# A change to a kernel

A Trainium2 kernel in Tile for eight cores. Each change is traced through the code before it is run; then its result is given, and at the end why.

## The inputs

From the reference program:

~~~python
kernel_name = 'mk_xattn_ffn_d2_seqx_r4_0787e5'
~~~

The reference program's inputs, by name, type and shape, before any split over the cores:

~~~text
x: bfloat16 [2, 1024, 256]
ctx_1024: bfloat16 [2, 77, 256]
L0_xattn_Wq: bfloat16 [256, 16, 64]
L0_xattn_Wk: bfloat16 [256, 16, 64]
L0_xattn_Wv: bfloat16 [256, 16, 64]
L0_xattn_scale_q: bfloat16 [64]
L0_xattn_scale_k: bfloat16 [64]
L0_xattn_Wo: bfloat16 [16, 64, 256]
L0_xattn_bo: bfloat16 [256]
L0_ffn_router_w: bfloat16 [256, 8]
L0_ffn_w_in: bfloat16 [8, 256, 256]
L0_ffn_b_in: bfloat16 [8, 256]
L0_ffn_w_out: bfloat16 [8, 256, 256]
L0_ffn_b_out: bfloat16 [8, 256]
L1_xattn_W: bfloat16 [256, 512]
L1_xattn_b: bfloat16 [256]
L1_ffn_router_w: bfloat16 [8, 256]
L1_ffn_router_b: bfloat16 [8]
L1_ffn_w1: bfloat16 [8, 1024, 256]
L1_ffn_b1: bfloat16 [8, 1024]
L1_ffn_w2: bfloat16 [8, 256, 1024]
L1_ffn_b2: bfloat16 [8, 256]
~~~

## The kernel

This version passes the check below.

~~~python
import concourse.bass as bass
import concourse.tile as tile
from concourse import mybir
BF = mybir.dt.bfloat16
F32 = mybir.dt.float32
ALU = mybir.AluOpType
ACT = mybir.ActivationFunctionType
AX = mybir.AxisListType
P = 128
NT = 2
TOK = 256
D = 256
NH = 16
DH = 64
NK = 77
E = 8
EPS_LN = 1e-5
EPS_RMS = 1e-6
GROUPS = [list(range(8))]
def input_shard_spec():
    all8 = ("core_a", "core_b", "hbm")
    return {
        "x": ("core_a", ("core_b", "hbm"), None),
        "ctx_1024": ("core_a", None, None),
        "L1_ffn_w1": (all8, None, None),
        "L1_ffn_w2": (all8, None, None),
    }
class Need:
    def __init__(self, *keys, **res):
        self.keys, self.res = keys, res
class Cost:
    def __init__(self, pe=0.0, act=0.0, dve=0.0, pool=0.0, lat=0.0, key=None, rel=None):
        self.pe, self.act, self.dve, self.pool, self.lat = pe, act, dve, pool, lat
        self.key, self.rel = key, rel or {}
class Sched:
    def __init__(self, res):
        self.streams, self.done = [], {}
        self.res = {k: [0.0] * n for k, n in res.items()}
        self.clk = dict(pe=0.0, act=0.0, dve=0.0, pool=0.0)
    def add(self, prio, gen, ready=0.0):
        self.streams.append([prio, len(self.streams), ready, gen, next(gen)])
    def ready(self, s):
        t = s[2]
        for k in s[4].keys:
            if k not in self.done:
                return None
            t = max(t, self.done[k])
        for r, n in s[4].res.items():
            free = sorted(self.res[r])
            if len(free) < n:
                return None
            t = max(t, free[n - 1])
        return t
    def run(self):
        while self.streams:
            cand = []
            for s in self.streams:
                r = self.ready(s)
                if r is not None:
                    cand.append((max(r, self.clk["pe"]), s[0], s[1], s))
            assert cand, "no stream can go on"
            now, _, _, s = min(cand, key=lambda c: c[:3])
            for r, n in s[4].res.items():
                self.res[r] = sorted(self.res[r])[n:]
            if now > self.clk["pe"] + 0.4:
                self.awake(now - self.clk["pe"] - 0.3)
            c = next(s[3])
            t = now
            if c.pe:
                t = self.clk["pe"] = now + c.pe
                t += 0.1
            for e in ("act", "dve", "pool"):
                w = getattr(c, e)
                if w:
                    t = self.clk[e] = max(t, self.clk[e]) + w
                    t += 0.06
            t += c.lat
            for r, n in c.rel.items():
                self.res[r] += [t] * n
            if c.key is not None:
                self.done[c.key] = t
            s[2] = t
            try:
                s[4] = next(s[3])
            except StopIteration:
                self.streams.remove(s)
def kernel(tc, ins, outs):
    nc = tc.nc
    from contextlib import ExitStack
    with ExitStack() as ctx:
        const = ctx.enter_context(tc.tile_pool(name="const", bufs=1))
        work = ctx.enter_context(tc.tile_pool(name="work", bufs=2))
        small = ctx.enter_context(tc.tile_pool(name="small", bufs=4))
        hpool = ctx.enter_context(tc.tile_pool(name="hpool", bufs=4))
        psum = ctx.enter_context(
            tc.tile_pool(name="psum", bufs=7, space=bass.MemoryType.PSUM)
        )
        idle = ctx.enter_context(
            tc.tile_pool(name="idle", bufs=1, space=bass.MemoryType.PSUM)
        )
        def ps(shape, dt=F32):
            return psum.tile(shape, dt, tag="ps", name="ps")
        nc.scalar.preload_act_table_set("natural_log_exp_and_others")
        ident = const.tile([P, P], BF, name="ident")
        nc.gpsimd.memset(ident[:], 1.0)
        nc.gpsimd.affine_select(
            out=ident[:], in_=ident[:], compare_op=ALU.is_equal, fill=0.0, base=0,
            pattern=[[-1, P]], channel_multiplier=1,
        )
        negh = const.tile([P, 1], F32, name="negh")
        nc.vector.memset(negh[:], -0.5)
        epsr = const.tile([P, 1], F32, name="epsr")
        nc.vector.memset(epsr[:], EPS_RMS)
        etile = const.tile([P, E], F32, name="etile")
        nc.vector.memset(etile[:], 2.718281828459045)
        ones64 = const.tile([P, P], BF, name="ones64")
        nc.vector.memset(ones64[:], 0.0)
        nc.vector.memset(ones64[0:64, 0:64], 1.0)
        nc.vector.memset(ones64[64:128, 64:128], 1.0)
        inv128 = const.tile([P, P], BF, name="inv128")
        nc.vector.memset(inv128[:], 1.0 / 128)
        onesc = const.tile([P, 1], BF, name="onesc")
        nc.vector.memset(onesc[:], 1.0)
        kTb = const.tile([P, 8, 2, NK], BF, name="kTb")
        nc.vector.memset(kTb[:], 0.0)
        v1 = const.tile([NK, NH, DH + 1], BF, name="v1")
        nc.vector.memset(v1[:, :, DH:DH + 1], 1.0)
        def load_w(name, eng, view, shape):
            t = const.tile(shape, BF, name=name)
            eng.dma_start(out=t[:], in_=view)
            return t
        def qkv_view(name):
            return ins[name][:, :, :].rearrange("(p k) h e -> p k (h e)", k=2)
        wi_v = ins["L0_ffn_w_in"][:, :, :].rearrange("e (p k) h -> p e k h", k=2)
        wo_v = ins["L0_ffn_w_out"][:, :, :].rearrange("e (p m) d -> p e m d", m=2)
        xs = load_w("xs", nc.sync, ins["x"][0, :, :].rearrange("(t p) d -> p t d", p=P), [P, NT, D])
        cs = load_w("cs", nc.scalar, ins["ctx_1024"][0, :, :], [NK, D])
        wk = load_w("wk", nc.sync, qkv_view("L0_xattn_Wk"), [P, 2, 1024])
        wq = load_w("wq", nc.scalar, qkv_view("L0_xattn_Wq"), [P, 2, 1024])
        sqk = const.tile([P, 2], BF, name="sqk")
        for i, nm in enumerate(("L0_xattn_scale_q", "L0_xattn_scale_k")):
            for hh in range(2):
                nc.sync.dma_start(
                    out=sqk[hh * 64:(hh + 1) * 64, i:i + 1],
                    in_=ins[nm][:].unsqueeze(1),
                )
        w1n = load_w(
            "w1n", nc.sync,
            ins["L1_ffn_w1"][0, :, :].rearrange("(p j) d -> p j d", j=8), [P, 8, D],
        )
        wv = load_w("wv", nc.scalar, qkv_view("L0_xattn_Wv"), [P, 2, 1024])
        w2n = load_w(
            "w2n", nc.sync,
            ins["L1_ffn_w2"][0, :, :].rearrange("(q p) h -> p q h", p=P), [P, 2, 1024],
        )
        wo = load_w(
            "wo", nc.sync,
            ins["L0_xattn_Wo"][:, :, :].rearrange("h e d -> (h e) d").rearrange("(c p) d -> p c d", p=P),
            [P, 8, D],
        )
        lw = load_w(
            "lw", nc.sync, ins["L1_xattn_W"][:, :].rearrange("(q p) d -> p q d", p=P), [P, 2, 512]
        )
        win, wout = [], []
        for q in range(2):
            win.append(load_w(f"win{q}", nc.sync, wi_v[:, 4 * q:4 * q + 4], [P, 4, 2, D]))
            wout.append(load_w(f"wout{q}", nc.sync, wo_v[:, 4 * q:4 * q + 4], [P, 4, 2, D]))
        sel = const.tile([P, 8, NK], BF, name="sel")
        nc.vector.tensor_scalar(
            out=sel[:], in0=ident[:, 0:8].unsqueeze(2).to_broadcast([P, 8, NK]),
            scalar1=-1.0, scalar2=None, op0=ALU.mult,
        )
        xnT = const.tile([P, 2, TOK], BF, name="xnT")
        cT = const.tile([P, 2, NK], BF, name="cT")
        qnT = const.tile([P, 8, TOK], BF, name="qnT")
        mts = [[const.tile([P, P], BF, name=f"mt{t}{h}") for h in range(2)] for t in range(NT)]
        for t in range(NT):
            for h in range(2):
                nc.gpsimd.memset(mts[t][h][:], 0.0)
        mT = [const.tile([P, TOK], BF, name=f"mT{h}") for h in range(2)]
        PT = const.tile([NK, 8, 2, TOK], BF, name="PT")
        x1 = const.tile([P, NT, D], F32, name="x1")
        x1T = [const.tile([P, 2, P], BF, name=f"x1T{t}") for t in range(NT)]
        x2 = const.tile([P, NT, D], F32, name="x2")
        x3 = const.tile([P, NT, D], F32, name="x3")
        x3T = const.tile([P, 2, TOK], BF, name="x3T")
        x4 = const.tile([P, NT, D], F32, name="x4")
        yb = [const.tile([P, D], BF, name=f"yb{t}") for t in range(NT)]
        binT = const.tile([P, 2, E], F32, name="binT")
        b1T = const.tile([P, 8, E], F32, name="b1T")
        rw1 = const.tile([P, 2, E], BF, name="rw1")
        lwT = const.tile([P, 4, D], BF, name="lwT")
        mb = const.tile([P, 2, P], BF, name="mb")
        sc = const.tile([P, 1], F32, name="sc")
        wsrc = [const.tile([P, 8, P], BF, name=f"wsrc{i}") for i in range(4)]
        wall = [const.tile([P, 8, 1024], BF, name=f"wall{i}") for i in range(4)]
        S = Sched(dict(ps=7, h0=4, h1=3, h2=3))
        wake = const.tile([P, 2 * P], BF, name="wake")
        nc.vector.memset(wake[:], 0.0)
        wps = idle.tile([P, 2 * P], F32, name="wps")
        def awake(us):
            for _ in range(int(us / 0.14)):
                nc.tensor.matmul(wps[:], lhsT=wake[:, 0:P], rhs=wake[:], start=True, stop=True)
        S.awake = awake
        for k, t in dict(
            x=3.2, ctx=3.4, wk=5.5, wq=7.1, sqk=7.5, w1n=9.0, wv=10.5, w2n=12.0, wo=13.5,
            lw=16.0, win0=18.0, win1=21.0, p0=28.0, p1=34.0, p2=40.0, p3=46.0,
        ).items():
            S.done[k] = t
        def layernorm(xin):
            yield Need()
            st = small.tile([P, 6], F32, name="st")
            nc.vector.bn_stats(out=st[:], in_=xin)
            mv = small.tile([P, 2], F32, name="mv")
            nc.vector.bn_aggr(out=mv[:], in_=st[:])
            ve = small.tile([P, 1], F32, name="ve")
            nc.vector.tensor_scalar_add(out=ve[:], in0=mv[:, 1:2], scalar1=EPS_LN)
            rs = small.tile([P, 1], F32, name="rs")
            nc.gpsimd.tensor_tensor(out=rs[:], in0=ve[:], in1=negh[:], op=ALU.pow)
            yield Cost(dve=0.85, pool=0.6)
            yield Need()
            xn = work.tile([P, D], BF, name="xn", bufs=3)
            nc.vector.tensor_scalar(
                out=xn[:], in0=xin, scalar1=mv[:, 0:1], scalar2=rs[:],
                op0=ALU.subtract, op1=ALU.mult,
            )
            yield Cost(dve=0.3)
            return xn
        def transpose_x(xn, dst, strided, key, rel=0):
            yield Need(ps=1)
            pt = ps([P, 2, P], BF)
            for k in range(2):
                src = xn[:].rearrange("p (a k) -> p k a", k=2)[:, k] if strided else xn[:, k * P:(k + 1) * P]
                nc.tensor.transpose(pt[:, k, :], src, ident[:])
            nc.vector.tensor_copy(out=dst, in_=pt[:])
            yield Cost(pe=0.12, dve=0.2, rel=dict(ps=1 + rel), key=key)
        small_in = {}
        def s_load():
            yield Need("xnT0", "xnT1")
            bob = load_w("bob", nc.gpsimd, ins["L0_xattn_bo"][:].partition_broadcast(P), [P, D])
            rw0 = load_w(
                "rw0", nc.gpsimd,
                ins["L0_ffn_router_w"][:, :].rearrange("(p k) e -> p k e", k=2), [P, 2, E],
            )
            binr = load_w("binr", nc.gpsimd, ins["L0_ffn_b_in"][:, :], [E, D])
            bout = load_w("bout", nc.gpsimd, ins["L0_ffn_b_out"][:, :], [E, D])
            rw1r = load_w("rw1r", nc.gpsimd, ins["L1_ffn_router_w"][:, :], [E, D])
            b1r = load_w("b1r", nc.gpsimd, ins["L1_ffn_b1"][:, :], [E, 1024])
            b2r = load_w("b2r", nc.gpsimd, ins["L1_ffn_b2"][:, :], [E, D])
            lbb = load_w("lbb", nc.gpsimd, ins["L1_xattn_b"][:].partition_broadcast(P), [P, D])
            rb1 = load_w("rb1", nc.gpsimd, ins["L1_ffn_router_b"][:].partition_broadcast(P), [P, E])
            small_in.update(bob=bob, rw0=rw0, binr=binr, bout=bout, rw1r=rw1r, b1r=b1r, b2r=b2r, lbb=lbb, rb1=rb1)
            yield Cost(pool=9.0, key="smalls")
        def s_x(t):
            yield Need("x")
            yield Cost()
            xn = yield from layernorm(xs[:, t, :])
            yield from transpose_x(xn, xnT[:, :, t * P:(t + 1) * P], True, f"xnT{t}")
        def s_c():
            yield Need("ctx", ps=1)
            pt = ps([P, 2, 80], BF)
            for k in range(2):
                nc.tensor.transpose(
                    pt[:, k, 0:NK], cs[:].rearrange("n (a k) -> n k a", k=2)[:, k], ident[0:NK, 0:NK]
                )
            nc.vector.tensor_copy(out=cT[:], in_=pt[:, :, 0:NK])
            yield Cost(pe=0.12, dve=0.15, rel=dict(ps=1), key="cT")
            yield Need("smalls", ps=1)
            mp = ps([P, 2])
            for k in range(2):
                nc.tensor.matmul(
                    mp[:, k:k + 1], lhsT=cs[:, k * P:(k + 1) * P], rhs=onesc[0:NK, :], start=True, stop=True
                )
            nc.vector.tensor_scalar(
                out=mb[:], in0=mp[:].unsqueeze(2).to_broadcast([P, 2, P]), scalar1=1.0 / NK, scalar2=None,
                op0=ALU.mult,
            )
            yield Cost(pe=0.1, dve=0.4, rel=dict(ps=1), key="mb")
        def s_sc():
            yield Need("sqk")
            nc.vector.scalar_tensor_tensor(
                out=sc[:], in0=sqk[:, 0:1], scalar=0.125, in1=sqk[:, 1:2], op0=ALU.mult, op1=ALU.mult
            )
            yield Cost(dve=0.1, key="sc")
        def inv_rms(src, shape):
            n = shape[1] * shape[2]
            sq = work.tile(shape, BF, name="sq")
            nc.scalar.activation(out=sq[:], in_=src, func=ACT.Square)
            return sq
        def inv_rms2(sq, shape):
            sp = ps(shape)
            nc.tensor.matmul(sp[:], lhsT=ones64[:], rhs=sq[:], start=True, stop=True)
            ln = work.tile(shape, F32, name="ln")
            nc.scalar.activation(out=ln[:], in_=sp[:], func=ACT.Ln, scale=1.0 / DH, bias=epsr[:])
            rr = work.tile(shape, F32, name="rr")
            nc.scalar.activation(out=rr[:], in_=ln[:], func=ACT.Exp, scale=-0.5)
            return rr
        def s_q(b):
            yield Need("xnT0", "xnT1", "wq", ps=2)
            qp = ps([P, 2, TOK])
            for i in range(2):
                c = 2 * b + i
                for k in range(2):
                    nc.tensor.matmul(
                        qp[:, i, :], lhsT=wq[:, k, c * P:(c + 1) * P], rhs=xnT[:, k, :],
                        start=(k == 0), stop=(k == 1),
                    )
            sq = inv_rms(qp[:], [P, 2, TOK])
            yield Cost(pe=0.43, act=0.5)
            yield Need()
            rr = inv_rms2(sq, [P, 2, TOK])
            nc.vector.tensor_tensor(out=qnT[:, 2 * b:2 * b + 2], in0=qp[:], in1=rr[:], op=ALU.mult)
            yield Cost(pe=0.21, act=1.05, dve=0.6, rel=dict(ps=2), key=f"q{b}")
        def s_k(b):
            yield Need("cT", "wk", ps=2)
            kp = ps([P, 4, NK])
            for i in range(4):
                c = 4 * b + i
                for k in range(2):
                    nc.tensor.matmul(
                        kp[:, i, :], lhsT=wk[:, k, c * P:(c + 1) * P], rhs=cT[:, k, :],
                        start=(k == 0), stop=(k == 1),
                    )
            sq = inv_rms(kp[:], [P, 4, NK])
            yield Cost(pe=0.35, act=0.4)
            yield Need("sc")
            rr = inv_rms2(sq, [P, 4, NK])
            for hh in range(2):
                pr = slice(hh * 64, hh * 64 + 64)
                nc.vector.scalar_tensor_tensor(
                    out=kTb[pr, 4 * b:4 * b + 4, hh, :], in0=kp[pr], scalar=sc[pr], in1=rr[pr],
                    op0=ALU.mult, op1=ALU.mult,
                )
            yield Cost(pe=0.13, act=0.8, dve=0.8, rel=dict(ps=2), key=f"k{b}")
        def s_v(b):
            yield Need("cT", "wv", ps=1)
            vp = ps([NK, 512])
            for k in range(2):
                nc.tensor.matmul(
                    vp[:], lhsT=cT[:, k, :], rhs=wv[:, k, b * 512:(b + 1) * 512],
                    start=(k == 0), stop=(k == 1),
                )
            nc.scalar.copy(
                out=v1[:, 8 * b:8 * b + 8, 0:DH], in_=vp[:].rearrange("n (h e) -> n h e", e=DH)
            )
            yield Cost(pe=0.43, act=0.5, rel=dict(ps=1), key=f"v{b}")
        def s_max(t, b):
            yield Need(f"q{b}", f"k{b // 2}", ps=1)
            sp = ps([P, 2, 2, NK])
            for i in range(2):
                c = 2 * b + i
                nc.tensor.matmul(
                    sp[:, i], lhsT=qnT[:, c, t * P:(t + 1) * P], rhs=kTb[:, c], start=True, stop=True,
                )
            nc.vector.reduce_max(
                out=mts[t][b // 2][:, 4 * (b % 2):4 * (b % 2) + 4],
                in_=sp[:].rearrange("p i j n -> p (i j) n"), axis=AX.X,
            )
            yield Cost(pe=0.14, dve=0.42, rel=dict(ps=1), key=f"m{t}{b}")
        def s_mT(t, h):
            yield Need(f"m{t}{2 * h}", f"m{t}{2 * h + 1}", ps=1)
            pt = ps([P, P], BF)
            nc.tensor.transpose(pt[:], mts[t][h][:], ident[:])
            nc.vector.tensor_copy(out=mT[h][:, t * P:(t + 1) * P], in_=pt[:])
            yield Cost(pe=0.06, dve=0.15, rel=dict(ps=1), key=f"mT{t}{h}")
        def s_p(c):
            h = c // 4
            yield Need(f"mT0{h}", f"mT1{h}", ps=1)
            sp = ps([NK, 2, TOK])
            for j in range(2):
                nc.tensor.matmul(sp[:, j, :], lhsT=kTb[:, c, j, :], rhs=qnT[:, c, :], start=True, stop=False)
                nc.tensor.matmul(
                    sp[:, j, :], lhsT=sel[:, 2 * (c % 4) + j, :], rhs=mT[h][:], start=False, stop=True
                )
            nc.scalar.activation(out=PT[:, c], in_=sp[:], func=ACT.Exp)
            if c == 7:
                dummy = small.tile([1, 1], F32, name="dummy")
                nc.scalar.activation(out=dummy[:], in_=PT[0:1, 7, 1, 0:1], func=ACT.Gelu_apprx_tanh)
            yield Cost(pe=0.43, act=0.5 if c < 7 else 2.0, rel=dict(ps=1), key=f"P{c}")
        def s_o(t):
            on = work.tile([P, NH, DH], BF, name="on")
            for hl in (range(0, 6), range(6, 12), range(12, 16)):
                n = len(hl)
                yield Need(*[f"P{c}" for c in range(hl[0] // 2, hl[-1] // 2 + 1)], "v0", "v1", ps=1)
                op = ps([P, n, DH + 1])
                for i, h in enumerate(hl):
                    nc.tensor.matmul(
                        op[:, i, :], lhsT=PT[:, h // 2, h % 2, t * P:(t + 1) * P], rhs=v1[:, h, :],
                        start=True, stop=True,
                    )
                rz = small.tile([P, 6], F32, name="rz")
                nc.vector.reciprocal(out=rz[:, 0:n], in_=op[:, :, DH])
                nc.vector.tensor_tensor(
                    out=on[:, hl[0]:hl[0] + n, :], in0=op[:, :, 0:DH],
                    in1=rz[:, 0:n].unsqueeze(2).to_broadcast([P, n, DH]), op=ALU.mult,
                )
                yield Cost(pe=0.04 * n, dve=0.2 + 0.07 * n, rel=dict(ps=1), lat=-0.6)
            oT = work.tile([P, 8, P], BF, name="oT")
            onf = on[:].rearrange("p h e -> p (h e)")
            for g in range(2):
                yield Need(ps=1)
                pt = ps([P, 4, P], BF)
                for c in range(4):
                    nc.tensor.transpose(pt[:, c, :], onf[:, (4 * g + c) * P:(4 * g + c + 1) * P], ident[:])
                if g == 0:
                    nc.vector.tensor_copy(out=oT[:, 0:4], in_=pt[:])
                    yield Cost(pe=0.22, dve=0.35, rel=dict(ps=1), lat=-0.3)
                else:
                    nc.scalar.copy(out=oT[:, 4:8], in_=pt[:])
                    yield Cost(pe=0.22, act=0.5, rel=dict(ps=1))
            yield Need("wo", "smalls", ps=1)
            ap_ = ps([P, D])
            nc.tensor.matmul(ap_[:], lhsT=ident[:], rhs=xs[:, t, :], start=True, stop=False)
            nc.tensor.matmul(ap_[:], lhsT=inv128[:], rhs=small_in["bob"][:], start=False, stop=False)
            for c in range(8):
                nc.tensor.matmul(ap_[:], lhsT=oT[:, c, :], rhs=wo[:, c, :], start=False, stop=(c == 7))
            nc.scalar.copy(out=x1[:, t, :], in_=ap_[:])
            yield Cost(pe=1.07, lat=0.05)
            xn = yield from layernorm(ap_[:])
            yield from transpose_x(xn, x1T[t][:], True, f"x1T{t}", rel=1)
        def s_route(t, xkey, xT, rw, rbias, name, brow, addto):
            yield Need(xkey, "smalls", "bT", ps=1)
            rw, brow = small_in.get(rw, rw1), small_in[brow]
            rbias = small_in.get(rbias)
            lp = ps([P, E])
            for k in range(2):
                nc.tensor.matmul(lp[:], lhsT=xT[:, k, :], rhs=rw[:, k, :], start=(k == 0), stop=(k == 1))
            lg = small.tile([P, E], F32, name="lg")
            if rbias is None:
                nc.vector.tensor_copy(out=lg[:], in_=lp[:])
            else:
                nc.vector.tensor_tensor(out=lg[:], in0=lp[:], in1=rbias[:], op=ALU.add)
            mx = small.tile([P, 8], F32, name="mx")
            nc.vector.max(out=mx[:], in_=lg[:])
            df = small.tile([P, E], F32, name="df")
            nc.vector.tensor_scalar(out=df[:], in0=lg[:], scalar1=mx[:, 0:1], scalar2=None, op0=ALU.subtract)
            pe = small.tile([P, E], F32, name="pe")
            nc.gpsimd.tensor_tensor(out=pe[:], in0=etile[:], in1=df[:], op=ALU.pow)
            yield Cost(pe=0.06, dve=0.5, pool=1.65, lat=0.1, rel=dict(ps=1))
            yield Need()
            sm = small.tile([P, 1], F32, name="sm")
            nc.vector.reduce_sum(out=sm[:], in_=pe[:], axis=AX.X)
            gm = small.tile([P, E], F32, name="gm")
            nc.vector.scalar_tensor_tensor(
                out=gm[:], in0=lg[:], scalar=mx[:, 1:2], in1=pe[:], op0=ALU.is_ge, op1=ALU.mult
            )
            rs = small.tile([P, 1], F32, name="rsm")
            nc.vector.reciprocal(out=rs[:], in_=sm[:])
            gate = small.tile([P, E], F32, name="gate")
            nc.vector.tensor_scalar(out=gate[:], in0=gm[:], scalar1=rs[:], scalar2=None, op0=ALU.mult)
            gates[name] = gate
            gb = small.tile([P, E], BF, name="gb")
            nc.vector.tensor_copy(out=gb[:], in_=gate[:])
            yield Cost(dve=0.6, key=name)
            yield Need(ps=1)
            pt = ps([E, P], BF)
            nc.tensor.transpose(pt[:], gb[:], ident[:])
            gT = small.tile([E, P], BF, name="gT")
            nc.vector.tensor_copy(out=gT[:], in_=pt[:])
            yield Cost(pe=0.06, dve=0.15, rel=dict(ps=1))
            yield Need(ps=1)
            bp = ps([P, D])
            nc.tensor.matmul(bp[:], lhsT=gT[:], rhs=brow[:], start=True, stop=True)
            key = addto(t, bp[:], None)
            yield Cost(pe=0.11, dve=0.4, rel=dict(ps=1), key=key)
        gates = {}
        count = {}
        def adder(name, base, acc, total, final):
            def add(t, src, scalar):
                n = count[name, t] = count.get((name, t), 0) + 1
                out = acc[:, t, :] if n < total or final is None else final[t][:]
                in1 = (base if n == 1 else acc)[:, t, :]
                if scalar is None:
                    nc.vector.tensor_tensor(out=out, in0=src, in1=in1, op=ALU.add)
                else:
                    nc.vector.scalar_tensor_tensor(
                        out=out, in0=src, scalar=scalar, in1=in1, op0=ALU.mult, op1=ALU.add
                    )
                return f"{name}{t}" if n == total else None
            return add
        add0 = adder("x2", x1, x2, 9, None)
        add1 = adder("y", x3, x4, 17, yb)
        def s_f0(t, e):
            yield Need(f"x1T{t}", "bT", f"win{e // 4}", ps=1, h0=1)
            wi = win[e // 4][:, e % 4]
            hp = ps([P, 2, P])
            for m in range(2):
                for k in range(2):
                    nc.tensor.matmul(
                        hp[:, m, :], lhsT=wi[:, k].rearrange("p (a m) -> p m a", m=2)[:, m],
                        rhs=x1T[t][:, k, :], start=(k == 0), stop=(k == 1),
                    )
            hT = hpool.tile([P, 2, P], BF, name="hT0")
            for m in range(2):
                nc.scalar.activation(
                    out=hT[:, m, :], in_=hp[:, m, :], func=ACT.Gelu_apprx_tanh, bias=binT[:, m, e:e + 1]
                )
            yield Cost(pe=0.22, act=0.51, rel=dict(ps=1))
            yield Need(f"g0{t}", ps=1)
            yp = ps([P, D])
            for m in range(2):
                nc.tensor.matmul(
                    yp[:], lhsT=hT[:, m, :], rhs=wout[e // 4][:, e % 4, m, :],
                    start=(m == 0), stop=(m == 1),
                )
            key = add0(t, yp[:], gates[f"g0{t}"][:, e:e + 1])
            yield Cost(pe=0.22, dve=0.4, rel=dict(ps=1, h0=1), key=key)
        def s_l1(t):
            yield Need("lwT", "mb", f"x2{t}", ps=2)
            lp = ps([P, D])
            for k in range(2):
                nc.tensor.matmul(lp[:], lhsT=mb[:, k, :], rhs=lwT[:, 2 + k, :], start=(k == 0), stop=False)
            nc.tensor.matmul(lp[:], lhsT=inv128[:], rhs=small_in["lbb"][:], start=False, stop=False)
            yield Cost(pe=0.33, lat=-0.4)
            xn = yield from layernorm(x2[:, t, :])
            x2T = work.tile([P, 2, P], BF, name="x2T")
            yield Need()
            pt = ps([P, 2, P], BF)
            for k in range(2):
                nc.tensor.transpose(pt[:, k, :], xn[:, k * P:(k + 1) * P], ident[:])
            nc.vector.tensor_copy(out=x2T[:], in_=pt[:])
            yield Cost(pe=0.12, dve=0.2, rel=dict(ps=1))
            yield Need()
            for k in range(2):
                nc.tensor.matmul(lp[:], lhsT=x2T[:, k, :], rhs=lwT[:, k, :], start=False, stop=(k == 1))
            nc.vector.tensor_tensor(out=x3[:, t, :], in0=lp[:], in1=x2[:, t, :], op=ALU.add)
            yield Cost(pe=0.22, dve=0.4, rel=dict(ps=1))
            xn = yield from layernorm(x3[:, t, :])
            yield from transpose_x(xn, x3T[:, :, t * P:(t + 1) * P], False, f"x3T{t}")
        def s_f1(half, e, ts):
            n = len(ts) * P
            tag = f"h{len(ts)}"
            tok = slice(ts[0] * P, ts[0] * P + n)
            per = 512 // n
            w1v = wall[2 * half][:, e].rearrange("p (k i h) -> p k i h", k=2, i=4)
            w2v_ = wall[2 * half + 1][:, e].rearrange("p (i d) -> p i d", i=4)
            yield Need(*[f"x3T{t}" for t in ts], f"p{2 * half}", "bT", ps=4 // per, **{tag: 1})
            hT = hpool.tile([P, 4, n], BF, name="hT1", tag=tag, bufs=3)
            for g in range(4 // per):
                hp = ps([P, per, n])
                for i in range(per):
                    j = g * per + i
                    for k in range(2):
                        nc.tensor.matmul(
                            hp[:, i, :], lhsT=w1v[:, k, j, :], rhs=x3T[:, k, tok],
                            start=(k == 0), stop=(k == 1),
                        )
                for i in range(per):
                    j = g * per + i
                    nc.scalar.activation(
                        out=hT[:, j, :], in_=hp[:, i, :], func=ACT.Gelu_apprx_tanh,
                        bias=b1T[:, 4 * half + j, e:e + 1],
                    )
            yield Cost(
                pe=8 * 0.0004167 * n, act=4 * (0.358 if n == 256 else 0.251),
                lat=-0.4 if n == 256 else 0, rel=dict(ps=4 // per),
            )
            for ti, t in enumerate(ts):
                yield Need(f"g1{t}", f"p{2 * half + 1}", ps=1)
                yp = ps([P, D])
                for j in range(4):
                    nc.tensor.matmul(
                        yp[:], lhsT=hT[:, j, ti * P:(ti + 1) * P], rhs=w2v_[:, j, :],
                        start=(j == 0), stop=(j == 3),
                    )
                key = add1(t, yp[:], gates[f"g1{t}"][:, e:e + 1])
                rel = dict(ps=1)
                lat = -0.56
                if ti == len(ts) - 1:
                    rel[tag] = 1
                    lat = 0
                yield Cost(pe=0.43, dve=0.4, lat=lat, rel=rel, key=key)
        def s_w1(half):
            yield Need("w1n", ps=1)
            pt = ps([P, 2, 4, P], BF)
            for k in range(2):
                for i in range(4):
                    nc.tensor.transpose(pt[:, k, i, :], w1n[:, 4 * half + i, k * P:(k + 1) * P], ident[:])
            nc.vector.tensor_copy(out=wsrc[2 * half][:], in_=pt[:].rearrange("p k i h -> p (k i) h"))
            yield Cost(pe=0.44, dve=0.6, rel=dict(ps=1), key=f"ws{2 * half}")
        def s_w2(half):
            w2v = w2n[:].rearrange("p q (a j) -> p q j a", j=8)
            yield Need("w2n", ps=1)
            pt = ps([P, 4, 2, P], BF)
            for i in range(4):
                for q in range(2):
                    nc.tensor.transpose(pt[:, i, q, :], w2v[:, q, 4 * half + i], ident[:])
            nc.vector.tensor_copy(out=wsrc[2 * half + 1][:], in_=pt[:].rearrange("p i q h -> p (i q) h"))
            yield Cost(pe=0.44, dve=0.6, rel=dict(ps=1), key=f"ws{2 * half + 1}")
        def s_bc():
            yield Need("ws0", "ws1", "ws2", "ws3")
            with tc.collective(
                replica_groups=GROUPS, shared_outs=[w[:] for w in wall], sems=4
            ) as cc:
                incs = []
                for i in range(4):
                    incs.append(cc.remote_dma_broadcast_einops(
                        wall[i][:], wsrc[i][:].rearrange("p a b -> p (a b)"),
                        remote_sem=cc.sems[i], repeat="R p f -> S p R f",
                    ))
                for i in range(4):
                    cc.wait_inc(cc.sems[i], incs[i], acquire=[wall[i][:]])
            yield Cost()
        def s_small():
            yield Need("smalls", ps=1)
            pt = ps([P, 12, E], BF)
            for m in range(2):
                nc.tensor.transpose(
                    pt[:, m, :], small_in["binr"][:].rearrange("e (a m) -> e m a", m=2)[:, m], ident[0:E, 0:E]
                )
            for j in range(8):
                nc.tensor.transpose(
                    pt[:, 2 + j, :], small_in["b1r"][:].rearrange("e (a j) -> e j a", j=8)[:, j], ident[0:E, 0:E]
                )
            for k in range(2):
                nc.tensor.transpose(pt[:, 10 + k, :], small_in["rw1r"][:, k * P:(k + 1) * P], ident[0:E, 0:E])
            nc.vector.tensor_copy(out=binT[:], in_=pt[:, 0:2])
            nc.vector.tensor_copy(out=b1T[:], in_=pt[:, 2:10])
            nc.vector.tensor_copy(out=rw1[:], in_=pt[:, 10:12])
            yield Cost(pe=0.4, dve=0.4, rel=dict(ps=1), key="bT")
        def s_lw():
            yield Need("lw", ps=1)
            pt = ps([P, 4, 2, P], BF)
            for kk in range(4):
                for q in range(2):
                    nc.tensor.transpose(pt[:, kk, q, :], lw[:, q, kk * P:(kk + 1) * P], ident[:])
            nc.vector.tensor_copy(out=lwT[:], in_=pt[:].rearrange("p a q e -> p a (q e)"))
            yield Cost(pe=0.44, dve=0.6, rel=dict(ps=1), key="lwT")
        for t in range(NT):
            S.add(0, s_x(t))
        S.add(1, s_c())
        S.add(1, s_sc())
        S.add(0.5, s_load())
        for b in range(2):
            S.add(2, s_k(b))
        for b in range(4):
            S.add(3 + b * 0.1, s_q(b))
            for t in range(NT):
                S.add(4 + b * 0.1, s_max(t, b))
        for h in range(2):
            for t in range(NT):
                S.add(2.5, s_mT(t, h))
        for c in range(8):
            S.add(5 + 0.1 * c, s_p(c))
        for b in range(2):
            S.add(4.5, s_v(b))
        for half in range(2):
            S.add(2.2, s_w1(half))
            S.add(2.2, s_w2(half))
        S.add(2.2, s_bc())
        S.add(7, s_small())
        S.add(7.5, s_lw())
        for t in range(NT):
            S.add(6 + 0.5 * t, s_o(t))
            S.add(10 + t, s_route(t, f"x1T{t}", x1T[t], "rw0", None, f"g0{t}", "bout", add0))
            for e in range(E):
                S.add(20 + 10 * t + e, s_f0(t, e))
            S.add(12 + t, s_l1(t))
            S.add(14 + t, s_route(t, f"x3T{t}", x3T[:, :, t * P:(t + 1) * P], "rw1", "rb1", f"g1{t}", "b2r", add1))
        units = (
            [(0, e, [0]) for e in range(6)]
            + [(0, e, [0, 1]) for e in range(6, 8)]
            + [(0, e, [1]) for e in range(4)]
            + [(1, e, [0, 1]) for e in range(8)]
            + [(0, e, [1]) for e in range(4, 6)]
        )
        for i, u in enumerate(units):
            S.add(50 + i, s_f1(*u))
        ET = mybir.EngineType
        with tc.manual_schedule(engines={ET.PE, ET.Activation, ET.DVE, ET.Pool}):
            S.run()
        ov = outs[0][:, :, :].rearrange("b s d -> (b s) d").rearrange("(r t p) d -> t p r d", t=NT, p=P)
        ev = [const.tile([P, 8, D], BF, name=f"ev{t}", tag=("wq", "wk")[t]) for t in range(NT)]
        with tc.collective(
            replica_groups=GROUPS, shared_outs=[e_[:] for e_ in ev], sems=2
        ) as cc:
            incs = []
            for t in range(NT):
                incs.append(cc.remote_dma_broadcast_einops(
                    ev[t][:], yb[t][:], remote_sem=cc.sems[t], repeat="R p f -> S p R f"
                ))
            for t in range(NT):
                cc.wait_inc(cc.sems[t], incs[t], acquire=[ev[t][:]])
        for t in range(NT):
            nc.sync.dma_start(out=ov[t], in_=ev[t][:])
~~~

## The check

Each version is built for the chip and then run in the instruction-level simulator with its race detector on. The run must end, and the outputs must be finite and agree with the reference within bounds. A version can fail by a data race, a semaphore race, a deadlock, NaN or inf, wrong values, a read of memory that it has not written, or a refusal by the build. The simulator fills memory that was never written with NaN and refuses most reads of bytes that still belong to an earlier tile. Tile gives a tile its slot at its first write; tiles of one tag take their slots in the order in which the code first writes them, while other ready work may be reordered; a deadlock over slots is found when the kernel is built.

## Change 1, to the kernel above

~~~diff
--- before.py
+++ after.py
@@ -64,6 +64,7 @@
                 self.res[r] = sorted(self.res[r])[n:]
             if now > self.clk["pe"] + 0.4:
                 self.awake(now - self.clk["pe"] - 0.3)
+                self.clk["pe"] = now - 0.3
             c = next(s[3])
             t = now
             if c.pe:
@@ -101,6 +102,8 @@
         def ps(shape, dt=F32):
             return psum.tile(shape, dt, tag="ps", name="ps")
         nc.scalar.preload_act_table_set("natural_log_exp_and_others")
+        wake = const.tile([P, 2 * P], BF, name="wake")
+        nc.vector.memset(wake[:], 0.0)
         ident = const.tile([P, P], BF, name="ident")
         nc.gpsimd.memset(ident[:], 1.0)
         nc.gpsimd.affine_select(
@@ -195,16 +198,14 @@
         wsrc = [const.tile([P, 8, P], BF, name=f"wsrc{i}") for i in range(4)]
         wall = [const.tile([P, 8, 1024], BF, name=f"wall{i}") for i in range(4)]
         S = Sched(dict(ps=7, h0=4, h1=3, h2=3))
-        wake = const.tile([P, 2 * P], BF, name="wake")
-        nc.vector.memset(wake[:], 0.0)
         wps = idle.tile([P, 2 * P], F32, name="wps")
         def awake(us):
-            for _ in range(int(us / 0.14)):
+            for _ in range(int(us / 0.22)):
                 nc.tensor.matmul(wps[:], lhsT=wake[:, 0:P], rhs=wake[:], start=True, stop=True)
         S.awake = awake
         for k, t in dict(
-            x=3.2, ctx=3.4, wk=5.5, wq=7.1, sqk=7.5, w1n=9.0, wv=10.5, w2n=12.0, wo=13.5,
-            lw=16.0, win0=18.0, win1=21.0, p0=28.0, p1=34.0, p2=40.0, p3=46.0,
+            x=2.3, ctx=2.5, wk=4.3, wq=5.9, sqk=7.6, wv=7.5, w1n=9.1, w2n=10.7, wo=12.6,
+            lw=13.4, win0=17.0, win1=20.0, p0=26.0, p1=32.0, p2=38.0, p3=44.0,
         ).items():
             S.done[k] = t
         def layernorm(xin):
~~~

### Trace

1. The hunks in order.
 - Hunk 1, `Sched.run`: after `self.awake(...)`, `self.clk["pe"] = now - 0.3` is added; only Python floats change.
 - Hunk 2: `wake` (`[P, 2*P]` BF, pool `const`) and its VectorE memset move to just after `preload_act_table_set`.
 - Hunk 3: the old `wake` lines go; the divisor in `awake` becomes 0.22; the `S.done` estimates change. No tile shape, tag or semaphore changes.

2. Name and first write of `wake`. The closure `awake` reads `wake[:, 0:P]` and `wake[:]`; the name is bound in the same function `kernel`, earlier than before. The write `nc.vector.memset(wake[:], 0.0)` covers all 256 columns and precedes `S.run()`. No other `wake` binding follows; `awake` is a different name. The RAW edge to TensorE is tracked by Tile. Closed by that memset.

3. Space. The tile is moved, not added: 512 bytes per partition either way, bufs=1, tag `wake`. The sum is unchanged.

4. Do all keys still exist? Old keys: x, ctx, wk, wq, sqk, w1n, wv, w2n, wo, lw, win0, win1, p0..p3, sixteen. New: x, ctx, wk, wq, sqk, wv, w1n, w2n, wo, lw, win0, win1, p0..p3, also sixteen. `Need("wv")` and the rest still resolve, so `ready` returns no extra None.

5. Does the clock line disturb the model? `now` is `max(r, clk["pe"])`, so inside the branch `now - 0.3 > clk["pe"] + 0.1`; the clock only rises. If the step has `c.pe`, the clock becomes `now + c.pe`, overwriting it. If not, later candidates may start from `now - 0.3` instead of the older clock. A later candidate with smaller `r` gets at least `now - 0.3`. No assertion depends on this.
 First trip: the clock is 0, and `s_load` waits for xnT0. `s_x(0)` has `Need("x")` at 2.3, gap 2.3 > 0.4, so `awake(2.0)` emits int(9.09)=9 matmuls and the clock goes to 2.0. `s_x(1)` then has `now` 2.3, gap 0.3, so no second burst. In the old form both would have emitted. Fewer idle matmuls, all on `wps`.

6. Are the idle matmuls legal? `wps` is `[128, 256]` F32, 1 KiB in one bank, pool `idle` bufs=1, with seven banks for `ps`: eight total. Each has start=True and stop=True, and nobody reads `wps`. Repeated writes come from TensorE alone, in program order, as the Trainium skill's PSUM page says of matmuls. No sharing with another tile, so `first_mm` clears only that bank.

7. Could the changed order deadlock over PSUM slots? Resources still count: `Need(ps=n)` takes n from a list of seven, and `c.rel` returns them. The time values alone moved. `s_q` takes 2 and allocates `qp` and then `sp` in a later step; `s_k` likewise, with `Need("sc")` between. The hazard is a deferred allocation, `sp`, that finds every slot held by a still-open tile.
 With slots taken from a free pool, open tiles never exceed seven, since the reservation covers `sp` before it is allocated. Each release is emitted after the last reader of that tile in the code: `s_q` releases after `tensor_tensor` on `qp` and `rr`. In `s_l1`, `ps=2` covers `lp` and `pt`, released one each. In `s_o`, `ap_` is held through layernorm, and transpose_x releases 1+1. `s_f1` with n=256 takes 2 and allocates two `hp`. Balanced on any order.

8. Could a hold-and-wait stop the Python loop? A stream holding ps across a yield next asks for: `s_k` "sc" (from sqk, no ps), `s_o` transposes (one more ps while holding `ap_`), others none. Two `s_o` hold at most two; `s_l1` holds at most two each and then asks nothing until releasing. `s_q`/`s_k` continuations need no ps. Progress remains, so the assert stays silent.

9. Non-PSUM rings. `sq` in `work` has bufs=2: several `s_q`/`s_k` streams may put out their first half before another's second half. Could three `sq` tiles open at once block? With ps=2 each out of seven, three streams can hold `qp` together. The third `sq` write on ScalarE would wait for the ones' matmul, emitted later; `ln` on ScalarE for the first stream comes behind the third Square, but the `sp` matmul of the first is on TensorE, and would be behind the third's `qp` matmuls only, which need no `sq`. The release of `sq` follows that matmul on PE, so ScalarE proceeds. No cycle.

10. `xn` bufs=3 and `small` bufs=4: `mv`, `rs` live across one yield with at most a few layernorms open (two t's per stage). `gate` tiles: names g00, g01, g10, g11 are four tiles, four slots. `gT`, `on`, `oT`, `x2T` have one per t, two slots. `hT0` four by h0=4; `hT1` tags three by h1, h2=3. These bounds do not depend on times.

11. Collective `s_bc` emission: needs ws0..ws3, whose estimates shift by about 1 us; the sends still depend on the `wsrc` copies and `wait_inc` acquires each `wall[i]`. The p-key consumers: could an `s_f1` be emitted before `s_bc`? It needs x3T, late after many stages, with p0=26; `s_bc` is ready near w2n 10.7 plus its copies, at priority 2.2. So the write of `wall` precedes in code. All cores run the same Python, so the same order.

12. Emission before data: `s_route` needs "smalls" and "bT", real keys. `wk` before `wq`, `wv`: DMA waits are Tile's; the estimates order only. Values do not depend on it.

13. Forecast: only order and filler count change. The riskiest access is the moved `wake` read, closed by its memset before `S.run()`; next is the reordered PSUM use, closed by the reservation in `Need(ps=...)`. A pass is expected.

Verdict before the run: it passes the check (chance of passing: 88 in 100).

### Result

The version deadlocked.

~~~text
concourse.bass_interp.DeadlockException: Deadlock detected!
Tile sq_302 (needed by I-303, InstActivation from kernel.py::289) is waiting for a slot of tag 'sq' (without tag= or offset=, a tile's tag is its name) of pool 'work' (bufs=2); all of that tag's slots are held by sq_256, sq_273.
If the tiles on a line above must be live at the same time, raise bufs= for their tag or give some of them another tag.
Core 0, ins I-306, InstMatmult from kernel.py::293 deadlocked waiting for instruction I-303, InstActivation from kernel.py::289 to complete in instruction I-306
Core 0, ins I-308, InstActivation from kernel.py::295 deadlocked waiting for instruction I-306, InstMatmult from kernel.py::293 to complete in instruction I-308
Core 0, ins I-308, InstActivation from kernel.py::295 deadlocked waiting for instruction I-303, InstActivation from kernel.py::289 to start in instruction I-308
Core 0, ins I-310, InstActivation from kernel.py::297 deadlocked waiting for instruction I-308, InstActivation from kernel.py::295 to complete in instruction I-310
Core 0, ins I-311, InstTensorTensor from kernel.py::313 deadlocked waiting for instruction I-303, InstActivation from kernel.py::289 to complete in instruction I-311
Core 0, ins I-311, InstTensorTensor from kernel.py::313 deadlocked waiting for instruction I-310, InstActivation from kernel.py::297 to complete in instruction I-311
Core 0, ins I-313, InstMatmult from kernel.py::340 deadlocked waiting for instruction I-306, InstMatmult from kernel.py::293 to start in instruction I-313
Core 0, ins I-314, InstMatmult from kernel.py::340 deadlocked waiting for instruction I-313, InstMatmult from kernel.py::340 to start in instruction I-314
Core 0, ins I-314, InstMatmult from kernel.py::340 deadlocked waiting for instruction I-306, InstMatmult from kernel.py::293 to start in instruction I-314
Core 0, ins I-315, InstTensorCopy from kernel.py::344 deadlocked waiting for instruction I-314, InstMatmul
~~~

## Trying a fix

The message says `sq_302`, written by I-303 (line 289, the Square), has no slot while `sq_256` and `sq_273` fill both. I-311 at line 313 marks `s_q`; the two holders are `s_k(0)` and `s_k(1)`, parked at `Need("sc")`. Their ones-matmuls come later in TensorE order than I-306, which waits for I-303. That closes the cycle; step 9 assumed the holders' matmuls came first. Recounted: `sqk=7.6` gives sc at 7.76 at the latest estimate, but `wq=5.9` starts `s_q(0)` near 5.91 and its second half near 7.0. Formerly, with `wq=7.1`, that half came at 8.19, after sc. The printed message is cut. Each open Square stream reserves two of seven PSUM slots, so three can be open; `sq` needs three buffers. This holds for any estimate, unlike retuning `sqk`.

~~~diff
--- before.py
+++ after.py
@@ -286,5 +286,5 @@
         def inv_rms(src, shape):
             n = shape[1] * shape[2]
-            sq = work.tile(shape, BF, name="sq")
+            sq = work.tile(shape, BF, name="sq", bufs=3)
             nc.scalar.activation(out=sq[:], in_=src, func=ACT.Square)
             return sq
~~~

With three `sq` slots, I-303 starts while both `s_k` tiles stay live, so I-306 can finish and TensorE reaches the other matmuls. A fourth open stream would need eight PSUM reservations out of seven. The added slot is 1 KiB per partition, small beside the four 16 KiB `wall` tiles. `ln` and `rr` are written and read inside one step. A later ring fault in the changed order remains a small risk. Chance of passing: 91 in 100.

The patched version passed the check.

The run confirms that the cycle over `sq` is gone and that no second fault shows; the patched version was not run on a chip. The patch cures the fault for the check and gives up only one more buffer per partition. "7.76 at the latest estimate" is false: 7.76 is the earliest, and with the `s_q(0)` half charged first the model gives 9.18. The bound of three rests on `ps=7`; raising it would call for more `sq` slots.

## Why change 1 failed

The deciding rule comes from the message plus the code: a slot is freed only after its tile's last access, and on each listed engine the order inside `manual_schedule` is the emitted one. A third Square can therefore wait safely only while a holder's matmul is emitted ahead of its own. In the passing kernel the same lines were protected by `wq=7.1, sqk=7.5`: `sc` came at about 7.69, so a parked `s_k` went first.

On a chip. The build stops while the instructions are being ordered, so no program exists and nothing reaches a chip.

The trace in hindsight. Step 9 went wrong. It found the right ring and the right third Square, then said the first stream's matmul "would be behind the third's `qp` matmuls only, which need no `sq`". That assumed the third stream stays in its first half until the parked ones resume. `s_q` has a bare `yield Need()` between its halves, while `s_k` has `yield Need("sc")`, so `s_q` can overtake. Running the printed costs from `x=2.3`, `ctx=2.5`, `wk=4.3`, `wq=5.9` and `sqk=7.6` would have shown it.

Step 8 named the `s_k` wait on "sc" but tested only whether the Python loop stalls, not what order it leaves on the engines. Step 12's "the estimates order only" is true of values, but order is exactly what decides a two-slot ring. Step 13 relied on the `Need(ps=...)` reservation, which bounds the open streams at three and so does not protect two `sq` slots; with the patched version's three slots that same bound is enough.

One smaller slip does not bear on this deadlock. Step 10 gives `gT` two slots and one tile per t, but it comes from `small` with `bufs=4` and `s_route` writes it four times.

To carry over. When a change moves the estimates that drive a hand-made issue order, recompute that order for each stream that parks holding a tile. Check that no stream whose tile finds every slot of its tag held can emit its own reader ahead of all the readers that would free a slot; with as many slots as streams allowed open, that case cannot arise.
